# A change to a kernel

A Trainium2 kernel in raw Bass. Each change is traced through the code before it is run; then its result is given, and at the end why.

## The inputs

From the reference program:

~~~python
kernel_name = 'mk_adj_resnorm_d1_adj_r2_7becdf'
_drawn_inputs = setup_inputs
def setup_inputs(seed: int=0):
    np.random.seed(seed)
    _w = jnp.asarray
    def _rec_inputs():
        import jax
        import jax.numpy as jnp
        _gk = jax.random.key(seed)
        x = -0.0002928 + 1 * jax.random.normal(jax.random.fold_in(_gk, 1), (64, 128, 256), jnp.float32)
        _a = jax.random.bernoulli(jax.random.fold_in(_gk, 2), 0.125, (64, 128, 128))
        _a = jnp.logical_or(_a, jnp.swapaxes(_a, -1, -2))
        _a = jnp.logical_or(_a, jnp.eye(128, dtype=bool))
        adj = _a.astype(jnp.int32)
        return (x, adj)
    x, adj = _rec_inputs()
    def _L0_gnn_setup():
        import jax, jax.numpy as jnp
        import numpy as np
        L = 3
        D = 256
        B, N = (8, 512)
        EPS = 1e-05
        def layernorm(x, gamma, beta):
            mu = jnp.mean(x, axis=-1, keepdims=True)
            var = jnp.var(x, axis=-1, keepdims=True)
            return (x - mu) * jax.lax.rsqrt(var + EPS) * gamma + beta
        key = jax.random.key(seed)
        ks = jax.random.split(key, 12)
        s = 1.0 / np.sqrt(D)
        node_features = jax.random.normal(ks[0], (B, N, D), dtype=jnp.float32)
        adjacency_matrix = jax.random.randint(ks[1], (B, N, N), 0, 2, dtype=jnp.int32)
        return {'node_features': node_features, 'adjacency_matrix': adjacency_matrix, 'attn_w': jax.random.normal(ks[2], (L, 2 * D), dtype=jnp.float32) * (1.0 / np.sqrt(2 * D)), 'attn_b': jax.random.normal(ks[3], (L,), dtype=jnp.float32) * 0.01, 'W1': jax.random.normal(ks[4], (L, D, 4 * D), dtype=jnp.float32) * s, 'b1': jnp.zeros((L, 4 * D), dtype=jnp.float32), 'W2': jax.random.normal(ks[5], (L, 4 * D, D), dtype=jnp.float32) * (1.0 / np.sqrt(4 * D)), 'b2': jnp.zeros((L, D), dtype=jnp.float32), 'g1': jnp.ones((L, D), dtype=jnp.float32), 'beta1': jnp.zeros((L, D), dtype=jnp.float32), 'g2': jnp.ones((L, D), dtype=jnp.float32), 'beta2': jnp.zeros((L, D), dtype=jnp.float32)}
    _L0_gnn_all = _L0_gnn_setup()
    _L0_gnn_in = {k: v for k, v in _L0_gnn_all.items() if k in ('attn_w', 'attn_b', 'W1', 'b1', 'W2', 'b2', 'g1', 'beta1', 'g2', 'beta2')}
    del _L0_gnn_all
    return {'x': x, 'adj': adj, 'L0_gnn_attn_w': _L0_gnn_in['attn_w'], 'L0_gnn_attn_b': _L0_gnn_in['attn_b'], 'L0_gnn_W1': _L0_gnn_in['W1'], 'L0_gnn_b1': _L0_gnn_in['b1'], 'L0_gnn_W2': _L0_gnn_in['W2'], 'L0_gnn_b2': _L0_gnn_in['b2'], 'L0_gnn_g1': _L0_gnn_in['g1'], 'L0_gnn_beta1': _L0_gnn_in['beta1'], 'L0_gnn_g2': _L0_gnn_in['g2'], 'L0_gnn_beta2': _L0_gnn_in['beta2']}
def setup_inputs(seed=0):
    import zlib
    import numpy as np
    out = dict(_drawn_inputs(seed))
    spreads = {'L0_gnn_b1': (0.0, 0.1),
     'L0_gnn_b2': (0.0, 0.1),
     'L0_gnn_g1': (1.0, 0.2),
     'L0_gnn_beta1': (0.0, 0.1),
     'L0_gnn_g2': (1.0, 0.2),
     'L0_gnn_beta2': (0.0, 0.1)}
    factors = {'L0_gnn_attn_b': 64.0}
    for name, (base, spread) in spreads.items():
        noise = np.random.default_rng([zlib.crc32(name.encode()), seed]).standard_normal(out[name].shape)
        drawn = base * np.exp(spread * noise) if base else spread * noise
        out[name] = jnp.asarray(drawn.astype(out[name].dtype))
    for name, factor in factors.items():
        out[name] = (out[name] * factor).astype(out[name].dtype)
    return out
~~~

## The kernel

This version passes the check below. Parts that the changes do not touch are left out, as marked.

~~~python
from contextlib import ExitStack
import concourse.bass as bass
from concourse import mybir
ALU = mybir.AluOpType
ACT = mybir.ActivationFunctionType
F32 = mybir.dt.float32
F32R = mybir.dt.float32r
I32 = mybir.dt.int32
AX_X = mybir.AxisListType.X
P = 128
EPS = 1e-5
MASKED = 1e30
SLOPE = 0.2
def gnn_layers_resnorm_kernel(nc, x, adj, attn_w, attn_b, W1, b1, W2, b2, g1, beta1, g2, beta2, y_dram):
    B, N, D = x.shape
    L, _, F = W1.shape
    G = 4
    NG = B // G
    U = L * NG
    KD = D // P
    KF = F // P
    T = G * N
    GD = G * D
    Q = 32
    C = P // Q
    assert N == P and T == 512 and NG == 16 and KD == 2 and KF == 8
    with ExitStack() as ctx:
        def sb(name, shape, dt=F32):
            return ctx.enter_context(nc.sbuf_tensor(name, shape, dt))
        def psum(name, shape):
            return ctx.enter_context(nc.psum_tensor(name, shape, F32))
        def sem(name):
            return ctx.enter_context(nc.semaphore(name))
        X = sb("X", [P, B * D])
        w1_raw = sb("w1_raw", [P, KD, F])
        w2_raw = sb("w2_raw", [P, KF, D])
        w1_hi = sb("w1_hi", [P, KD, F], F32R)
        w1_lo = sb("w1_lo", [P, KD, F], F32R)
# ... lines 39 to 41 left out
        w1_parts = nc.dram_tensor("w1_parts", [L - 1, 2, KD * F // T, P, T], F32, kind="Internal").ap()
        w2_parts = nc.dram_tensor("w2_parts", [L - 1, 2, KF * D // T, P, T], F32, kind="Internal").ap()
        masks = nc.dram_tensor("masks", [NG, P, T], F32, kind="Internal").ap()
        z_parts = nc.dram_tensor("z_parts", [P, GD], F32, kind="Internal").ap()
# ... lines 46 to 48 left out
        bias_attn = sb("bias_attn", [P, L])
# ... lines 50 to 54 left out
        cols_raw = sb("cols_raw", [L * (KF + 2 * KD), P])
        cols = sb("cols", [P, L * (KF + 2 * KD)])
        b1_cols = cols[:, 0:L * KF].rearrange("p (l k) -> p l k", l=L)
        g1_cols = cols[:, L * KF:L * (KF + KD)].rearrange("p (l k) -> p l k", l=L)
        beta1_cols = cols[:, L * (KF + KD):L * (KF + 2 * KD)].rearrange("p (l k) -> p l k", l=L)
        table_junk = sb("table_junk", [P, 1])
        ident = sb("ident", [P, P])
        minus_half = sb("minus_half", [P, 2 * G])
        adj_in = sb("adj_in", [P, T], I32)
        adj_second = sb("adj_second", [P, T], I32)
        blocked = sb("blocked", [P, T])
        dot_junk = sb("dot_junk", [P, 2, D])
# ... lines 67 to 73 stand in the diff
        neg_max = sb("neg_max", [P, G])
        first_max = sb("first_max", [P, G])
        prob = sb("prob", [P, T])
        row_sum = sb("row_sum", [P, G])
# ... lines 78 to 80 left out
        x_hi = sb("x_hi", [P, GD], F32R)
        x_lo = sb("x_lo", [P, GD], F32R)
        res1 = sb("res1", [P, GD])
# ... lines 84 to 87 left out
        z1 = sb("z1", [P, GD])
        zt_raw = sb("zt_raw", [P, C, G * KD, Q])
        ht_hi = sb("ht_hi", [P, G * KD, N], F32R)
        ht_lo = sb("ht_lo", [P, G * KD, N], F32R)
        act_hi = sb("act_hi", [P, KF, T], F32R)
        act_lo = sb("act_lo", [P, KF, T], F32R)
        res2 = sb("res2", [P, GD])
# ... lines 95 to 106 left out
        ps_mlp = psum("ps_mlp", [P, 2, T])
        ps_hid = [psum(f"ps_hid{i}", [P, T]) for i in range(3)]
        ps_scores = psum("ps_scores", [P, T])
        cols_in = sem("cols_in")
        cols_mm = sem("cols_mm")
        cols_done = sem("cols_done")
        rows_in = sem("rows_in")
# ... lines 114 to 119 stand in the diff
        adj_landed = sem("adj_landed")
        adj_second_in = sem("adj_second_in")
        w1_in = sem("w1_in")
        w2_in = sem("w2_in")
# ... lines 124 to 137 left out
        dots_done = sem("dots_done")
        neg_si_done = sem("neg_si_done")
        sj_zeroed = sem("sj_zeroed")
        sj_blocks_done = sem("sj_blocks_done")
        sj_stored = sem("sj_stored")
        sj_in = sem("sj_in")
# ... lines 144 to 147 left out
        neg_scores_done = sem("neg_scores_done")
# ... lines 149 to 154 left out
        pt_done = sem("pt_done")
# ... lines 156 to 169 left out
        first_h_hi = sem("first_h_hi")
# ... lines 171 to 183 left out
        z2_done = sem("z2_done")
        x_step = sem("x_step")
# ... lines 186 to 207 left out
        PIECES = KD * F // T
# ... lines 209 to 212 left out
        def xg(u):
            return X[:, bass.ds(group(u) * GD, GD)]
        def xb(u, b):
            return X[:, bass.ds(group(u) * GD + b * D, D)]
# ... lines 217 to 220 left out
        def rows4(params, u):
            return params[:, bass.ds(layer(u), 1), :].broadcast_to([P, G, D])
        def col(params, u, c):
            return params[:, bass.ds(layer(u), 1), c]
        def mask_of(u):
# ... lines 226 to 231 stand in the diff
            return res1[:, :]
        def scores_of(u):
            if isinstance(u, int) and u == 2:
                return flat(zt_raw.rearrange("p c n q -> p c (n q)"))[:, 0:T]
# ... lines 236 to 242 left out
        def need(eng, semaphore, value):
            if not isinstance(value, int) or value > 0:
                eng.wait_ge(semaphore, value)
        def hold(eng, semaphore, value):
            need(eng, semaphore, value)
            if not isinstance(value, int):
                eng.sem_inc(held, 1)
        def run_steps(eng, start, first_step, step, finish):
# ... lines 251 to 270 left out
            step(U - 3, add=True, out=True, dots=False, scores=False)
            step(U - 2, add=True, out=True, dots=False, scores=False, mix=False, tail_shift=0)
# ... lines 273 to 275 left out
        def scale_x(eng, u):
            hold(eng, z2_done, G * u + G + 1)
            eng.tensor_tensor(by_graph(xg(u)), by_graph(xg(u)), rows4(g2_rows, u), ALU.mult).then_inc(x_step, 1)
        def shift_x(eng, u):
            hold(eng, x_step, 2 * u + 2)
            eng.tensor_tensor(by_graph(xg(u)), by_graph(xg(u)), rows4(beta2_rows, u), ALU.add).then_inc(x_step, 1)
        ctx.enter_context(nc.allow_non_contiguous_dma(reason="3072 small parameters go down the partitions, once"))
        block = ctx.enter_context(nc.Block())
        def rows_of(src, first=0, count=L):
            return src[first:first + count, :].rearrange("(o l) d -> o l d", o=1).broadcast_to([P, count, src.shape[1]])
        @block.sync
        def _(sp):
            def load_x(g, count, landed):
                sp.dma_start(X[:, g * GD:(g + count) * GD].rearrange("p (b d) -> p b d", b=count * G),
                             x[g * G:(g + count) * G, :, :].rearrange("b i d -> i b d")).then_inc(landed, 16)
# ... lines 291 to 327 left out
            def load_w1_halves(l):
                sp.wait_ge(piece_stored, 32 * 2 * PIECES * l)
                for half in range(2):
                    sp.wait_ge(hid_mm, KF * (l * NG - 1) + (half + 1) * KF // 2)
                    for part, tile in enumerate((w1_hi, w1_lo)):
                        sp.dma_start(tile[:, :, half * T:(half + 1) * T].bitcast(F32),
                                     w1_parts[l - 1, part, :, :, :].rearrange("(k h) p f -> h p k f", k=KD)[half]
                                     ).then_inc(w1_half_in[half], 16)
            def load_w2(l):
                sp.wait_ge(mlp_mm, 2 * l * NG)
                for part, tile in enumerate((w2_hi, w2_lo)):
                    sp.dma_start(flat(tile).rearrange("p (j f) -> p j f", f=T).bitcast(F32),
                                 w2_parts[l - 1, part, :, :, :].rearrange("j p f -> p j f")).then_inc(w2_parts_in, 16)
            def store_z(u):
                if not (isinstance(u, int) and u == 1):
# ... lines 343 to 345 left out
            def load_zt(u):
                hold(sp, z1_stored, 16 * u)
                hold(sp, ht_lo_done, u)
                if isinstance(u, int) and u == 1:
# ... lines 350 to 353 left out
                                 quarters[c]).then_inc(zt_in, 16)
            def store_sj(u):
                sp.wait_ge(sj_blocks_done, u - 1)
                sp.dma_start(sj_parts, sj_blocks[:, :]).then_inc(sj_stored, 16)
# ... lines 358 to 364 stand in the diff
                             sj_parts.rearrange("(o a s) r -> o a s r", o=1, a=C)[:, :, 0:G, :]
                             .rearrange("o a b r -> o a (b r)").broadcast_to([P, C, G * Q])).then_inc(sj_in, 16)
            def start():
                load_x(0, 1, x_in[0])
                load_adj(0)
                sp.wait_ge(x_in[0], 16)
                load_x(1, 1, x_in[1])
                load_adj(1)
                load_x(2, 1, x_in[2])
                sp.wait_ge(adj_landed, 16)
                load_adj(2)
                first = 0
                for src in (b1, g1, beta1):
                    count = L * src.shape[1] // P
# ... lines 379 to 385 stand in the diff
                    sp.dma_start(tile[:, 0:1, :], rows_of(src, 0, 1)).then_inc(rows_in, 16)
                load_x(3, 1, x_in[3])
                store_mask(0)
                store_mask(1)
                store_mask(2)
            def first_step():
                sp.wait_ge(adj_landed, 32)
                load_adj(4)
                load_x(4, 1, x_in[4])
# ... lines 395 to 398 left out
                for tile, src in ((wi_rows, attn_w[1:L, 0:D]), (wj_rows, attn_w[1:L, D:2 * D])):
                    sp.dma_start(tile[:, 1:L, :], src.rearrange("(o l) d -> o l d", o=1)
                                 .broadcast_to([P, L - 1, D])).then_inc(x_in[5], 16)
                spread_sj(3)
# ... lines 403 to 405 left out
                load_x(5, 3, x_in[5])
                spread_sj(4)
# ... lines 408 to 412 left out
            def step(t, dots=True, scores=True, mix=True, mlp=True, close=True, out=False,
# ... lines 414 to 417 left out
                if piece is not None and piece[0] == 1 and piece[1] == 1:
                    j = piece[2]
                    need(sp, x_late, 16 * j)
                    sp.dma_start(X[:, bass.ds(8 * GD + 2 * GD * j, 2 * GD)].rearrange("p (b d) -> p b d", b=2 * G),
                                 x[bass.ds(8 * G + 2 * G * j, 2 * G), :, :].rearrange("b i d -> i b d")).then_inc(x_late, 16)
                if add:
                    n = t - 1 - LAST
                    if not (isinstance(n, int) and n == 0):
# ... lines 426 to 478 left out
        def _(pool):
            def compare(u):
# ... lines 481 to 497 left out
                for b in range(G):
                    tok = slice(b * N, (b + 1) * N)
                    last = pool.affine_select(out=mask[:, tok], in_=mask[:, tok], compare_op=ALU.not_equal, fill=0.0,
                                              base=0, pattern=[[-1, N]], channel_multiplier=1)
                last.then_inc(blocked_done, 1)
# ... lines 503 to 522 left out
            def inverse_deviations(variances, means, scratch, exponents, norm_step, first):
# ... lines 524 to 526 left out
                pool.wait_ge(norm_step, first + 2)
                pool.tensor_tensor(rstd, var, exponents, ALU.pow).then_inc(norm_step, 1)
                pool.wait_ge(norm_step, first + 3)
# ... lines 530 to 544 left out
            def x_low_2():
                pool.wait_ge(x_hi_done, 3)
                pool.wait_ge(mix_mm, 4)
                pool.tensor_tensor(x_lo[:, :], xg(2), x_hi[:, :].bitcast(F32), ALU.subtract).then_inc(x_lo_done, 1)
            def shift_rows(first, count):
                part = slice(first, first + count)
# ... lines 551 to 561 left out
            def add_input(u):
                n = u - LAST
                hold(pool, x_step, 2 * u + 3)
                hold(pool, y_in, 16 * n + 16)
                if not (isinstance(n, int) and n == 0):
# ... lines 567 to 572 left out
            def last_deviations(norm, first, count=1):
                pair = slice(first, first + count)
                pool.wait_ge(last_moments_done[norm], first + count)
                pool.tensor_scalar(last_var[:, norm, pair], last_moments[:, norm, pair, 1], EPS, None, ALU.add
                                   ).then_inc(last_var_done[norm], 1)
                pool.wait_ge(last_var_done[norm], max(first, 1))
# ... lines 579 to 584 left out
            def shift_residual(u):
                pool.wait_ge(c1_done, 1 if isinstance(u, int) and u < 2 else 2)
                hold(pool, q_step, 2 * u + 1)
                pool.tensor_tensor(by_graph(xg(u)), by_graph(xg(u)), rows4(c1_rows, u), ALU.add
                                   ).then_inc(q_step, 1)
# ... lines 590 to 597 stand in the diff
                pool.wait_ge(norm_const, 1)
                compare(0)
                compare(1)
                compare(2)
# ... lines 602 to 604 left out
                pool.wait_ge(sj_blocks_done, 2)
# ... lines 606 to 624 left out
            def step(t, dots=True, scores=True, mix=True, mlp=True, close=True, out=False,
# ... lines 626 to 635 left out
                if ahead and add:
                    if scores:
# ... lines 638 to 663 left out
        def _(act):
            def x_high(u):
                need(act, mix_mm, 2 * u)
                need(act, x_lo_done, u)
                act.activation(x_hi[:, :], xg(u), ACT.Copy).then_inc(x_hi_done, 1)
# ... lines 669 to 677 left out
            def pt_high(u):
# ... lines 679 to 681 left out
                act.activation(pt_hi[:, :], ps_scores[:, :], ACT.Copy).then_inc(pt_hi_done, 1)
            def normalise(dst, src, first, done):
                for b in range(G):
                    act.activation(dst(b), src(b), ACT.Identity, bias=scratch[:, 3, first + b:first + b + 1],
                                   scale=scratch[:, 1, first + b:first + b + 1]).then_inc(done, 1)
# ... lines 687 to 694 left out
            def normalise2(u):
                act.wait_ge(norm_step, 4 * u + 16)
                normalise((lambda b: xb(u, b)), (lambda b: res2[:, b * D:(b + 1) * D]), G, z2_done)
            def first_h_high():
                act.wait_ge(zt_mm, 1)
                for k in range(KD):
                    act.activation(ht_hi[:, :, :].rearrange("p (b k) i -> p k b i", k=KD)[:, k],
                                   ps_mix[:, k, :].rearrange("p (b i) -> p b i", b=G), ACT.Identity,
                                   bias=col(beta1_cols, 0, k), scale=col(g1_cols, 0, k)
                                   ).then_inc((first_h_hi, ht_hi_done)[k], 1)
            def first_h_whole():
                act.wait_ge(first_h_hi, 1)
                act.wait_ge(ht_hi_done, 1)
                for k in range(KD):
                    act.activation(ps_mix[:, k, :], ps_mix[:, k, :], ACT.Identity, bias=col(beta1_cols, 0, k),
                                   scale=col(g1_cols, 0, k)).then_inc(ht_step, 1)
            def h_high(u):
                hold(act, zt_in, 16 * C * u)
                for k in range(KD):
                    part = zt_raw[:, :, :, :].rearrange("p a (b k) r -> p k a b r", k=KD)[:, k]
                    act.activation(part, part, ACT.Identity, bias=col(beta1_cols, u, k), scale=col(g1_cols, u, k)
# ... lines 716 to 718 left out
                hold(act, ht_step, KD * u + KD)
                act.activation(by_quarter(ht_hi), zt_raw[:, :, :, :].rearrange("p a n r -> p n a r"), ACT.Copy
                               ).then_inc(ht_hi_done, 1)
            def gelu(u, c):
                act.wait_ge(hid_mm, KF * u + c + 1)
                if c == 0:
                    need(act, mlp_mm, 2 * u)
                act.activation(ps_hid[c % 3][:, :], ps_hid[c % 3][:, :], ACT.Gelu, bias=col(b1_cols, u, c)
                               ).then_inc(gelu_done, 1)
                act.wait_ge(gelu_done, KF * u + c + 1)
                act.activation(act_hi[:, c, :], ps_hid[c % 3][:, :], ACT.Copy).then_inc(act_hi_done, 1)
            def load_table(func):
                act.activation(table_junk[:, 0:1], ident[:, 0:1], func)
            def start():
                for tile, src, landed in ((wj_rows, attn_w[0:1, D:2 * D], attn_in[0]),
                                          (wi_rows, attn_w[0:1, 0:D], attn_in[1])):
                    act.dma_start(tile[:, 0:1, :], src.rearrange("(o l) d -> o l d", o=1).broadcast_to([P, 1, D])
# ... lines 736 to 743 stand in the diff
                softmax_numerators(0)
                act.dma_start(w2_raw[:, :, :], W2[0, :, :].rearrange("(k p) d -> p k d", p=P)).then_inc(w2_in, 16)
                pt_high(0)
                act.wait_ge(w1_in, 16)
                act.activation(w1_hi[:, :, :], w1_raw[:, :, :], ACT.Copy).then_inc(w1_hi_done, 1)
                act.wait_ge(x_in[1], 16)
                x_high(1)
                act.wait_ge(cols_mm, 1)
# ... lines 752 to 757 stand in the diff
                softmax_numerators(1)
                first_h_whole()
                pt_high(1)
                softmax_numerators(2)
                load_table(ACT.Gelu)
            def first_step():
                for c in range(KF):
                    gelu(0, c)
                    if c == 1:
                        act.wait_ge(x_in[2], 16)
# ... lines 768 to 772 left out
                act.wait_ge(x_in[3], 16)
# ... lines 774 to 778 left out
            def step(t, dots=True, scores=True, mix=True, mlp=True, close=True, out=False,
                     piece=None, last_of=None, first_of=None, raw=None, update=True, before_last=False, ahead=True,
                     add=False, tail_load=False, tail_shift=None, known=False, kept=True):
                if mlp:
                    for c in range(KF):
                        gelu(t, c)
                        if scores and c == 1:
# ... lines 786 to 788 left out
                if scores:
# ... lines 790 to 794 left out
                if scores:
# ... lines 796 to 798 left out
            def finish():
                act.wait_ge(norm3_step, 4 * (U - 2 - LAST) + 4)
                for b in range(G):
                    act.activation(tail_b(0, b), tail_b(0, b), ACT.Identity, bias=scratch3[:, 3, b:b + 1],
                                   scale=scratch3[:, 1, b:b + 1]).then_inc(tail_y_done, 1)
            run_steps(act, start, first_step, step, finish)
        @block.vector
        def _(dve):
            def dots(u, which, first):
                weights, dot = (wi_rows, si_raw) if which == "si" else (wj_rows, neg_sj)
                if which == "sj" and isinstance(u, int) and u < 2:
                    dot = first_neg_sj[:, u, :]
                for b in range(G):
                    n = first + b
                    need(dve, dots_done, 2 * G * u + n - 1)
                    dve.scalar_tensor_tensor(dot_junk[:, n % 2, :], xb(u, b), -1.0, row(weights, u), ALU.mult,
                                             ALU.mult, accum_out=dot[:, b:b + 1]).then_inc(dots_done, 1)
            def weights_and_x(u, late):
                if isinstance(u, int) and u < 5:
                    dve.wait_ge(x_in[u], 16)
                else:
                    dve.wait_ge(x_in[5], 48)
                need(dve, x_late, 16 * late)
            def own_dots(u, first=0, late=0):
                weights_and_x(u, late)
                need(dve, neg_si_done, u)
                dots(u, "si", first)
            def source_dots(u, first=G, late=0):
                weights_and_x(u, late)
                if not (isinstance(u, int) and u < 3):
                    dve.wait_ge(sj_blocks_done, u - 2)
                dots(u, "sj", first)
                if not (isinstance(u, int) and u < 2):
# ... lines 832 to 837 stand in the diff
                if isinstance(u, int) and u == 0:
                    dve.wait_ge(bias_in, 16)
# ... lines 840 to 846 stand in the diff
                    dve.wait_ge(sj_in, 16 * (u - 1))
                if kept:
                    dve.wait_ge(mask_in, 16 * (u - NG + 1))
                else:
                    dve.wait_ge(blocked_done, u + 1)
                hold(dve, neg_si_done, u + 1)
                if not (isinstance(u, int) and u == 2):
                    need(dve, prob_done, G * u)
                scores = scores_of(u)
# ... lines 856 to 862 stand in the diff
                                                        sj_rows[:, :].rearrange("p (a b r) -> p b a r", b=G, a=C)[:, b],
                                                        neg_si[:, b:b + 1],
                                                        mask_of(u)[:, tok].rearrange("p (a r) -> p a r", a=C),
                                                        ALU.add, ALU.add)
                last.then_inc(neg_scores_done, 1)
            def leaky_minimum(u):
                scores = scores_of(u)
                dve.wait_ge(neg_scores_done, u + 1)
                dve.scalar_tensor_tensor(scores, scores, SLOPE, scores, ALU.mult, ALU.min).then_inc(leaky_done, 1)
                dve.wait_ge(leaky_done, u + 1)
                dst = first_max if isinstance(u, int) and u == 2 else neg_max
                dve.tensor_reduce(dst[:, :], by_graph(scores), AX_X, ALU.min).then_inc(neg_max_done, 1)
            def invert_sums(u):
                dve.wait_ge(prob_done, G * u + G)
                need(dve, res1_done, G * u)
                dve.reciprocal(row_inv[:, :], row_sum[:, :]).then_inc(row_inv_done, 1)
            def x_low(u):
                dve.wait_ge(x_hi_done, u + 1)
                need(dve, mix_mm, 2 * u)
                dve.tensor_tensor(x_lo[:, :], xg(u), x_hi[:, :].bitcast(F32), ALU.subtract).then_inc(x_lo_done, 1)
            def pt_low(u):
                dve.wait_ge(pt_hi_done, u + 1)
                need(dve, mix_mm, 2 * u)
                dve.tensor_tensor(pt_lo[:, :], ps_scores[:, :], pt_hi[:, :].bitcast(F32), ALU.subtract
                                  ).then_inc(pt_done, 1)
            def add_mix(u, i):
                if i == 0:
                    dve.wait_ge(row_inv_done, u + 1)
                    need(dve, z1_done, G * u)
                    if not (isinstance(u, int) and u < 4):
# ... lines 893 to 897 left out
            def statistics(n, first, src, src_done, per_src, stats, stats_done, moments_done, part):
                if part != 1:
                    need(dve, moments_done, G * n + first)
                for b in range(G // 2 if part == 1 else 0, G // 2 if part == 0 else G):
                    if b % (G // per_src) == 0:
                        (hold if per_src == 1 else need)(dve, src_done, per_src * n + b // (G // per_src) + 1)
# ... lines 904 to 924 left out
            def z_blocks(u):
# ... lines 926 to 929 left out
                dve.transpose(blocks_of(u).rearrange("p (c n r) -> p c n r", c=C, n=G * KD),
                              z1[:, :].rearrange("p (n c s) -> p c n s", n=G * KD, c=C)).then_inc(z1_blocks_done, 1)
# ... lines 932 to 935 left out
            def first_h_low():
                dve.wait_ge(first_h_hi, 1)
                dve.wait_ge(ht_hi_done, 1)
                dve.wait_ge(ht_step, KD)
# ... lines 940 to 943 left out
            def h_low(u):
                dve.wait_ge(ht_hi_done, u + 1)
                dve.wait_ge(hid_mm, KF * u)
                dve.tensor_tensor(by_quarter(ht_lo), zt_raw[:, :, :, :].rearrange("p a n r -> p n a r"),
                                  by_quarter(ht_hi).bitcast(F32), ALU.subtract).then_inc(ht_lo_done, 1)
# ... lines 949 to 954 left out
            def add_mlp(u):
                dve.wait_ge(q_step, 2 * u + 2)
                dve.wait_ge(z2_done, G * u + 1)
                if isinstance(u, int) and u == 0:
                    dve.wait_ge(z1_stored, 16)
                for i in range(2):
                    dve.wait_ge(mlp_mm, 2 * u + i + 1)
                    dve.tensor_tensor(res2[:, i * T:(i + 1) * T], ps_mlp[:, i, :],
                                      X[:, bass.ds(group(u) * GD + i * T, T)], ALU.add).then_inc(res2_done, 1)
# ... lines 964 to 974 left out
            def add_tail_input():
                dve.wait_ge(tail_in_done, 1)
                for b in range(G):
                    dve.wait_ge(tail_scaled, b + 1)
                    last = dve.scalar_tensor_tensor(tail_b(0, b), res2[:, b * D:(b + 1) * D],
                                                    scratch[:, 1, G + b:G + b + 1], tail_b(0, b), ALU.mult, ALU.add)
                last.then_inc(res3_done, 1)
            def last_graphs_added(first, count):
                src = ps_mix[:, 0, 0:D] if first == 3 else ps_mlp[:, first // 2, 0:count * D]
                dve.tensor_tensor(res2[:, first * D:(first + count) * D], src,
                                  X[:, bass.ds(group(U - 1) * GD + first * D, count * D)], ALU.add
# ... lines 986 to 991 left out
            def last_scale(b):
                dve.wait_ge(last_moments_done[0], b + 1)
                dve.scalar_tensor_tensor(res2[:, b * D:(b + 1) * D], res2[:, b * D:(b + 1) * D],
                                         last_moments[:, 0, b, 0:1], row(g2_rows, U - 1), ALU.subtract, ALU.mult
                                         ).then_inc(last_scaled, 1)
            def last_input(b):
                dve.wait_ge(last_scaled, b + 1)
                dve.wait_ge(last_rstd_done[0], max(b, 1))
                dve.scalar_tensor_tensor(tail_b(1, b), res2[:, b * D:(b + 1) * D], last_rstd[:, 0, b:b + 1],
# ... lines 1001 to 1004 left out
            def last_normalise(b):
                dve.wait_ge(last_rstd_done[1], max(b, 1))
                dve.tensor_scalar(tail_b(1, b), tail_b(1, b), last_moments[:, 1, b, 0:1], last_rstd[:, 1, b:b + 1],
                                  ALU.subtract, ALU.mult).then_inc(last_y_done[b // 2], 1)
# ... lines 1009 to 1013 left out
            def start():
# ... lines 1015 to 1018 left out
                source_dots(0, 0)
                dve.wait_ge(attn_in[1], 16)
                own_dots(0, G)
                own_scores(0, G)
# ... lines 1023 to 1046 stand in the diff
                invert_sums(1)
                first_h_low()
                pt_low(1)
                source_dots(3, 0)
            def first_step():
# ... lines 1052 to 1063 left out
                own_dots(3, G)
                own_scores(3, G)
# ... lines 1066 to 1079 left out
                own_dots(4)
                first_shifts(2)
                source_dots(4)
                own_scores(4)
# ... lines 1084 to 1166 left out
            def finish():
# ... lines 1168 to 1176 left out
                for b in range(2):
                    last_statistics(0, b, res2[:, b * D:(b + 1) * D])
# ... lines 1179 to 1185 left out
                last_statistics(0, 2, res2[:, 2 * D:3 * D])
# ... lines 1187 to 1198 left out
                last_statistics(0, 3, res2[:, 3 * D:4 * D])
# ... lines 1200 to 1211 left out
        def _(pe):
            def split_product(dst, products, done=None):
                last = None
                for n, (stationary, moving) in enumerate(products):
                    last = pe.matmul(dst, stationary, moving, start=(n == 0), stop=(n == len(products) - 1))
# ... lines 1217 to 1228 stand in the diff
                    pe.wait_ge(neg_scores_done, u + 1)
                else:
                    pe.wait_ge(pt_done, u)
                for b in range(G):
                    last = pe.transpose(ps_scores[:, b * N:(b + 1) * N], prob[:, b * N:(b + 1) * N], ident[:, :])
                last.then_inc(pt_mm, 1)
            def mix_neighbours(u):
                pe.wait_ge(pt_done, u + 1)
                pe.wait_ge(x_lo_done, u + 1)
                if isinstance(u, int) and u == 1:
                    pe.wait_ge(ht_lo_done, 1)
                else:
                    need(pe, res1_done, G * u)
                for b in range(G):
                    tok, feat = slice(b * N, (b + 1) * N), slice(b * D, (b + 1) * D)
                    split_product(ps_mix[:, b // 2, (b % 2) * D:(b % 2 + 1) * D],
                                  [(pt_hi[:, tok], x_hi[:, feat]), (pt_hi[:, tok], x_lo[:, feat]),
                                   (pt_lo[:, tok], x_hi[:, feat])],
                                  mix_mm if b % 2 else None)
            def transpose_first_z():
                pe.wait_ge(res1_done, G)
                for b in range(G):
                    pe.wait_ge(z1_done, b + 1)
                    for k in range(KD):
                        last = pe.transpose(ps_mix[:, k, b * N:(b + 1) * N], z1[:, b * D + k * P:b * D + (k + 1) * P],
                                            ident[:, :])
                last.then_inc(zt_mm, 1)
            def first_product(u, c, first_of=None):
                cols = slice(c * P, (c + 1) * P)
                dst = ps_hid[c % 3][:, :]
                def moving(tile, k):
                    return tile[:, :, :].rearrange("p (b k) i -> p k b i", k=KD)[:, k]
                if isinstance(u, int) and u == 0 and c == KF // 2:
# ... lines 1262 to 1266 left out
                need(pe, act_lo_done, KF * u + max(c - 2, 0))
                for n, w in enumerate((w1_hi, w1_lo)):
                    for k in range(KD):
# ... lines 1270 to 1272 left out
                for k in range(KD):
                    last = pe.matmul(dst, w1_hi[:, k, cols], moving(ht_lo, k), start=False, stop=(k == KD - 1))
                last.then_inc(hid_mm, 1)
            def first_pair():
# ... lines 1277 to 1279 left out
                for dst, cols in pairs:
                    for n, w in enumerate((w1_hi, w1_lo)):
                        for k in range(KD):
# ... lines 1283 to 1290 left out
                for dst, cols in pairs:
                    for k in range(KD):
                        last = pe.matmul(dst, w1_hi[:, k, cols], moving(ht_lo, k), start=False, stop=(k == KD - 1))
                    last.then_inc(hid_mm, 1)
            def second_product(u, b, first_of=None):
                tok = slice(b * N, (b + 1) * N)
                dst = ps_mlp[:, b // 2, (b % 2) * D:(b % 2 + 1) * D]
                if b == 3 and isinstance(u, int) and u == U - 1:
                    pe.wait_ge(res1_done, G * U)
                    dst = ps_mix[:, 0, 0:D]
                if b == 0:
                    if isinstance(u, int) and u == 0:
# ... lines 1303 to 1306 left out
                    need(pe, res2_done, 2 * u)
                for c in range(KF):
                    if b == 0:
                        pe.wait_ge(act_hi_done, KF * u + c + 1)
                    pe.matmul(dst, act_hi[:, c, tok], w2_hi[:, c, :], start=(c == 0), stop=False)
                    pe.matmul(dst, act_hi[:, c, tok], w2_lo[:, c, :], start=False, stop=False)
                for c in range(KF):
                    if b == 0:
                        pe.wait_ge(act_lo_done, KF * u + c + 1)
                    last = pe.matmul(dst, act_lo[:, c, tok], w2_hi[:, c, :], start=False, stop=(c == KF - 1))
                if b % 2:
                    last.then_inc(mlp_mm, 1)
                elif b == 2 and isinstance(u, int) and u == U - 1:
# ... lines 1320 to 1333 stand in the diff
                for c in range(2, KF):
                    first_product(0, c)
                    if c == 2:
                        mix_neighbours(1)
                    if c == 3:
# ... lines 1339 to 1345 left out
            def step(t, dots=True, scores=True, mix=True, mlp=True, close=True, out=False,
# ... lines 1347 to 1357 left out
                if scores:
# ... lines 1359 to 1385 left out
~~~

## The check

Each version is built for the chip and then run in the instruction-level simulator with its race detector on. The run must end, and the outputs must be finite and agree with the reference within bounds. A version can fail by a data race, a semaphore race, a deadlock, NaN or inf, wrong values, a read of memory that it has not written, or a refusal by the build. The simulator fills memory that was never written with NaN and refuses most reads of bytes that still belong to an earlier tile.

## Change 1, to the kernel above

~~~diff
--- before.py
+++ after.py
@@ -67,7 +67,9 @@
         si_raw = sb("si_raw", [P, G])
         neg_si = sb("neg_si", [P, G])
         neg_sj = sb("neg_sj", [P, Q])
-        first_neg_sj = sb("first_neg_sj", [P, 2, G])
+        first_neg_sj = sb("first_neg_sj", [P, 3, G])
+        attn_raw = sb("attn_raw", [2 * KD, P])
+        attn_cols = sb("attn_cols", [P, 2 * KD])
         sj_blocks = sb("sj_blocks", [P, Q])
         sj_rows = sb("sj_rows", [P, T])
         neg_scores = sb("neg_scores", [P, T])
@@ -114,6 +116,12 @@
         rows_late = sem("rows_late")
         attn_in = [sem("attn_in_sj"), sem("attn_in_si")]
         bias_in = sem("bias_in")
+        attn_raw_in = sem("attn_raw_in")
+        attn_cols_mm = sem("attn_cols_mm")
+        attn_cols_done = sem("attn_cols_done")
+        xt_mm = sem("xt_mm")
+        xt_done = [sem("xt_done_1"), sem("xt_done_2")]
+        first_dots_mm = sem("first_dots_mm")
         compared = sem("compared")
         x_in = [sem(f"x_in_{g}") for g in range(5)] + [sem("x_in_5_7")]
         x_late = sem("x_late")
@@ -226,6 +234,12 @@
             if isinstance(u, int) and u in (1, 2):
                 return res2[:, (u - 1) * T:u * T]
             return blocked[:, :]
+        def xt_of(u):
+            return X[:, (7 + u) * GD:(8 + u) * GD].rearrange("p (k t) -> p k t", k=KD)
+        def first_dots_of(u):
+            return ps_hid[2 - u][:, 0:2 * G].rearrange("p (b w) -> p w b", b=G)
+        def spread_of(u):
+            return ps_mlp[:, 0, :] if u == 2 else ps_scores[:, :]
         def blocks_of(u):
             if isinstance(u, int) and u in (1, 2):
                 return res2[:, :] if u == 1 else flat(w1_raw)[:, 0:GD]
@@ -358,7 +372,7 @@
             def spread_sj(u, stored=False):
                 if not stored:
                     store_sj(u)
-                if not (isinstance(u, int) and u == 2):
+                if not (isinstance(u, int) and u == 3):
                     hold(sp, neg_scores_done, u)
                 hold(sp, sj_stored, 16 * (u - 1))
                 sp.dma_start(sj_rows[:, :].rearrange("p (a n) -> p a n", a=C),
@@ -379,7 +393,6 @@
                     sp.dma_start(cols_raw[first:first + count, :], src.rearrange("l (k p) -> (l k) p", p=P)
                                  ).then_inc(cols_in, 16)
                     first += count
-                spread_sj(2)
                 sp.wait_ge(adj_second_in, 16)
                 load_adj(3)
                 for tile, src in ((c1_rows, beta1), (b2_rows, b2), (g1_rows, g1)):
@@ -590,8 +603,9 @@
             def start():
                 pool.memset(ident[:, :], 0.0).then_inc(ident_done, 1)
                 pool.memset(minus_half[:, :], -0.5).then_inc(norm_const, 1)
-                for i, free in enumerate((z2_done, x_step)):
-                    pool.memset(res2[:, i:i + 1], 0.0).then_inc(free, 1)
+                for i, (free, count) in enumerate(((z2_done, 1), (x_step, 1), (sj_blocks_done, 1), (sj_stored, 16),
+                                                   (sj_in, 16))):
+                    pool.memset(res2[:, i:i + 1], 0.0).then_inc(free, count)
                 pool.wait_ge(ident_done, 1)
                 pool.affine_select(out=ident[:, :], in_=ident[:, :], compare_op=ALU.not_equal, fill=1.0, base=0,
                                    pattern=[[-1, P]], channel_multiplier=1).then_inc(ident_done, 1)
@@ -736,8 +750,12 @@
                                   ).then_inc(landed, 16)
                 act.dma_start(bias_attn[:, :], attn_b.rearrange("(o l) -> o l", o=1).broadcast_to([P, L])
                               ).then_inc(bias_in, 16)
+                act.dma_start(attn_raw[:, :], attn_w[0:1, :].rearrange("o (r p) -> (o r) p", p=P)
+                              ).then_inc(attn_raw_in, 16)
                 act.wait_ge(ident_done, 2)
                 load_table(ACT.Exp)
+                act.wait_ge(attn_cols_mm, 1)
+                act.activation(attn_cols[:, :], ps_hid[2][:, 0:2 * KD], ACT.Copy, scale=-1.0).then_inc(attn_cols_done, 1)
                 act.wait_ge(x_in[0], 16)
                 x_high(0)
                 act.dma_start(w1_raw[:, :, :], W1[0, :, :].rearrange("(k p) f -> p k f", p=P)).then_inc(w1_in, 16)
@@ -752,6 +770,8 @@
                 act.activation(cols[:, :], ps_hid[2][:, 0:L * (KF + 2 * KD)], ACT.Copy).then_inc(cols_done, 1)
                 act.wait_ge(w2_in, 16)
                 act.activation(w2_hi[:, :, :], w2_raw[:, :, :], ACT.Copy).then_inc(w2_hi_done, 1)
+                act.wait_ge(xt_mm, 2)
+                act.activation(xt_of(2), ps_mlp[:, :, :], ACT.Copy).then_inc(xt_done[1], 1)
                 normalise1(0)
                 act.wait_ge(cols_done, 1)
                 first_h_high()
@@ -832,6 +852,17 @@
                     dve.wait_ge(dots_done, 2 * G * u + first + G)
                     need(dve, sj_stored, 16 * (u - 2))
                     dve.transpose(sj_blocks[:, :], neg_sj[:, :]).then_inc(sj_blocks_done, 1)
+            def first_xt():
+                dve.wait_ge(xt_mm, 1)
+                dve.tensor_copy(xt_of(1), ps_mlp[:, :, :]).then_inc(xt_done[0], 1)
+            def first_source(u):
+                dve.wait_ge(first_dots_mm, u)
+                dve.tensor_copy(first_neg_sj[:, u, :], first_dots_of(u)[:, 1, :]).then_inc(dots_done, 2 * G)
+            def first_own_scores(u):
+                dve.wait_ge(first_dots_mm, u)
+                dve.wait_ge(neg_scores_done, u)
+                dve.tensor_scalar(neg_si[:, :], first_dots_of(u)[:, 0, :], bias_attn[:, 0:1], None, ALU.subtract
+                                  ).then_inc(neg_si_done, 1)
             def own_scores(u, first=0):
                 dve.wait_ge(dots_done, 2 * G * u + first + G)
                 need(dve, neg_scores_done, u)
@@ -840,7 +871,7 @@
                 dve.tensor_scalar(neg_si[:, :], si_raw[:, :], bias_attn[:, bass.ds(layer(u), 1)], None, ALU.subtract
                                   ).then_inc(neg_si_done, 1)
             def masked_scores(u, kept=False):
-                first = isinstance(u, int) and u < 2
+                first = isinstance(u, int) and u < 3
                 if first:
                     dve.wait_ge(scores_mm, u + 1)
                 else:
@@ -856,7 +887,7 @@
                 for b in range(G):
                     tok = slice(b * N, (b + 1) * N)
                     if first:
-                        last = dve.scalar_tensor_tensor(scores[:, tok], ps_scores[:, tok], neg_si[:, b:b + 1],
+                        last = dve.scalar_tensor_tensor(scores[:, tok], spread_of(u)[:, tok], neg_si[:, b:b + 1],
                                                         mask_of(u)[:, tok], ALU.add, ALU.add)
                     else:
                         last = dve.scalar_tensor_tensor(scores[:, tok].rearrange("p (a r) -> p a r", a=C),
@@ -1023,24 +1054,23 @@
                 masked_scores(0)
                 leaky_minimum(0)
                 x_low(0)
-                source_dots(1, 0)
+                first_xt()
                 invert_sums(0)
                 pt_low(0)
-                source_dots(2, -G)
+                first_source(1)
                 add_mix(0, 0)
                 statistics1(0, 0)
                 add_mix(0, 1)
                 statistics1(0, 1)
                 aggregate1(0)
                 first_deviations(0)
-                own_dots(1, 2 * G)
-                own_scores(1, 2 * G)
+                first_own_scores(1)
                 masked_scores(1)
                 first_shifts(0)
                 leaky_minimum(1)
                 split_w1()
-                own_dots(2, G)
-                own_scores(2, G)
+                first_source(2)
+                first_own_scores(2)
                 x_low(1)
                 masked_scores(2)
                 leaky_minimum(2)
@@ -1217,12 +1247,33 @@
                 if done is not None:
                     last.then_inc(done, 1)
             def spread_scores(u):
-                pe.wait_ge(dots_done, (G, 3 * G)[u])
-                need(pe, pt_done, u)
-                for b in range(G):
-                    last = pe.transpose(ps_scores[:, b * N:(b + 1) * N], first_neg_sj[:, u, b:b + 1].broadcast_to([P, N]),
+                pe.wait_ge(dots_done, (G, 4 * G, 6 * G)[u])
+                if u == 2:
+                    pe.wait_ge(xt_done[1], 1)
+                else:
+                    need(pe, pt_done, u)
+                for b in range(G):
+                    last = pe.transpose(spread_of(u)[:, b * N:(b + 1) * N], first_neg_sj[:, u, b:b + 1].broadcast_to([P, N]),
                                         ident[:, :])
                 last.then_inc(scores_mm, 1)
+            def turn_x(u):
+                pe.wait_ge(x_in[u], 16)
+                if u == 2:
+                    pe.wait_ge(xt_done[0], 1)
+                for b in range(G):
+                    for k in range(KD):
+                        last = pe.transpose(ps_mlp[:, k, b * N:(b + 1) * N], X[:, u * GD + b * D + k * P:u * GD + b * D + (k + 1) * P],
+                                            ident[:, :])
+                last.then_inc(xt_mm, 1)
+            def first_dots(u):
+                pe.wait_ge(attn_cols_done, 1)
+                pe.wait_ge(xt_done[u - 1], 1)
+                by_part = attn_cols[:, :].rearrange("p (w k) -> p k w", k=KD)
+                for b in range(G):
+                    for k in range(KD):
+                        last = pe.matmul(ps_hid[2 - u][:, 2 * b:2 * b + 2], xt_of(u)[:, k, b * N:(b + 1) * N], by_part[:, k],
+                                         start=(k == 0), stop=(k == KD - 1))
+                last.then_inc(first_dots_mm, 1)
             def transpose_probs(u):
                 pe.wait_ge(prob_done, G * u + G)
                 if isinstance(u, int) and u < 2:
@@ -1320,14 +1371,22 @@
                     last.then_inc(last_mlp_2, 1)
             def start():
                 pe.wait_ge(ident_done, 2)
+                pe.wait_ge(attn_raw_in, 16)
+                pe.transpose(ps_hid[2][:, 0:2 * KD], attn_raw[:, :], ident[0:2 * KD, 0:2 * KD]).then_inc(attn_cols_mm, 1)
                 spread_scores(0)
+                turn_x(1)
                 transpose_probs(0)
+                first_dots(1)
                 mix_neighbours(0)
                 spread_scores(1)
+                turn_x(2)
                 pe.wait_ge(cols_in, 16 * N_COLS)
+                pe.wait_ge(attn_cols_done, 1)
                 count = L * (KF + 2 * KD)
                 pe.transpose(ps_hid[2][:, 0:count], cols_raw[:, :], ident[0:count, 0:count]).then_inc(cols_mm, 1)
                 transpose_first_z()
+                first_dots(2)
+                spread_scores(2)
             def first_step():
                 first_pair()
                 pe.wait_ge(cols_done, 1)
~~~

### Trace

1. Hunks in order.
 - Buffers: `first_neg_sj` grows to 3; `attn_raw` [4,128] and `attn_cols` [128,4] are new.
 - Semaphores: six names for attn, xt and dots.
 - Views: `xt_of(u)` is X columns 8·GD or 9·GD; `first_dots_of(u)` is `ps_hid[2-u][:,0:8]`; `spread_of(2)` is `ps_mlp` bank 0.
 - Sync: `spread_sj(2)` leaves, and the exemption moves to u == 3.
 - Pool: three more memsets pre-increment `sj_blocks_done`, `sj_stored` and `sj_in`.
 - Scalar: one DMA, the `attn_cols` copy and the `xt_of(2)` copy.
 - Vector: `first_xt`, `first_source` and `first_own_scores` replace the dots of u = 1, 2; `masked_scores` treats u < 3 as first.
 - Tensor: `turn_x`, `first_dots`, one early transpose, and `spread_scores(2)`.

2. Are the values right? `attn_raw` row r holds attn_w[0, 128r:128r+128], so r = w·2+k, with w = 0 own and w = 1 source. The copy with `scale=-1.0` gives negated columns. `by_part[:, k]` is [128,2] with step 2. `turn_x` puts X of graph b, half k, transposed at [:, k, b·128]; the copy keeps that shape (2×512 = 1024 = GD). `first_dots` contracts over 128 features for k = 0, 1 with `start=(k == 0)`. Each graph's group of two finishes before the next graph's start clears the bank's bits, and the next graph uses other columns. Output column 2b+w matches `"p (b w) -> p w b"`. Own minus `bias_attn[:, 0:1]` equals the old -si - bias. The values agree.

3. Does `dots_done` keep its count? `source_dots(0, 0)` gives 4, `own_dots(0, G)` 8, `first_source(1)` adds 8 for 16, `first_source(2)` adds 8 for 24. `spread_scores` waits 4, 16, 24. `source_dots(3, 0)` then needs 24+n-1, which 24 meets for n = 0. The count closes. Whether the builder accepts an increment of 8 on a compute instruction is not settled by printed lines.

4. Does removing u = 2's block exchange break later waits? The old u = 2 left `sj_blocks_done` 1, `sj_stored` 16, `sj_in` 16. Pool now supplies exactly these. For u = 3, Vector waits `sj_blocks_done` 1 and `sj_stored` 16, then transposes to reach 2. Sync waits 2, stores to reach 32, holds 32, and loads `sj_rows` so `sj_in` reaches 32; `masked_scores(3)` waits 16·2. Each of those thresholds needs both contributions, and the DMA follows the waits on 16. With u == 3 exempt from `neg_scores_done`, `sj_rows` has no earlier reader, because `masked_scores(2)` no longer reads it. These close.

5. Is X at 8·GD free? Early loads are groups 0 to 7. The late load writes 8·GD+2·GD·j in `step`. By then Sync has run `spread_sj(4)`, which holds `neg_scores_done` 4. Vector's increments there follow `first_source(2)`, which waited `first_dots_mm` 2, after Tensor's reads of both `xt_of` areas. Closed.

6. `ps_mlp`: `turn_x(1)` writes it, Vector copies (`xt_done[0]`), `turn_x(2)` waits that, Scalar copies (`xt_done[1]`), and `spread_scores(2)` waits that before writing bank 0. `masked_scores(2)` reads it as the single PSUM tensor. The next writer, `second_product(0, 0)`, waits `act_hi_done` 1. Scalar reaches `gelu(0, 0)` only after `softmax_numerators(2)`, which uses the minimum that follows `masked_scores(2)`; its wait lines are left out. Nothing suspicious shows.

7. Is there a cycle? Tensor runs turn 1, probs 0, dots 1, mix 0, spread 1, turn 2, cols, first z, dots 2, spread 2. Vector reaches `first_xt` before `invert_sums(0)`; `first_source(1)` follows `pt_low(0)` and needs dots 1, which waits only `xt_done[0]` and `attn_cols_done`. `first_source(2)` needs dots 2, behind `transpose_first_z`, whose `z1_done` comes from Scalar after `xt_mm` 2, already given before `cols_mm`. No cycle shows.

8. `ps_hid[2]`: the early transpose is read by Scalar, and the cols transpose waits `attn_cols_done`. `ps_hid[1]`: dots 1 is read by `first_source(1)` and `first_own_scores(1)`, both before `first_source(2)` on the in-order Vector queue. Tensor waits 24 in `spread_scores(2)` before it can go further, which covers both reads.

9. `ps_hid[0]`: who may overwrite dots 2? It is read twice: by `first_source(2)`, which increments `dots_done` to 24, and by the next Vector instruction, `first_own_scores(2)`, through `first_dots_of(u)[:, 0, :]`, which increments `neg_si_done` to 3. Tensor's next work after `spread_scores(2)` is `first_pair`. The loop after it begins at c = 2 and `gelu(0, 0)` reads `ps_hid[0]`, so `first_pair` writes `ps_hid[0]` and `ps_hid[1]`. The wait on 24 covers the first read only.

10. Can some other wait cover the second read? The first products use `w1_hi`, `w1_lo` and, by the shape of the loops, `ht_hi`. `w1_hi` comes from Scalar. `w1_lo` comes from `split_w1`, which stands before `first_source(2)`. `ht_hi` is from `first_h_high`, issued right after `normalise1(0)`, with no dependence on u = 2's own scores. `ht_lo` would cover it, since `first_h_low` follows `first_own_scores(2)`, but the `ht_lo` products form a separate later loop. `mix_neighbours(1)` needs `pt_done` 2, so `transpose_probs(1)` must lie in the left-out lines of `first_pair`; it waits `prob_done` 8, which depends on `leaky_minimum(1)`, again before the second read. `neg_scores_done` 3 and `x_lo_done` 2 are met later on Tensor. Lines 1277 to 1279 and 1283 to 1290 are left out, so an unusual wait there cannot be excluded, but no need of the old kernel would put one on u = 2's own scores.

11. What does that mean on the machine? Four transposes into `ps_mlp` separate the wait on 24 from the first matmul into `ps_hid[0]`, and the Vector read is short, so values would probably survive. Time is not an order. The Trainium skill, on its PSUM page, says a TensorE write and a VectorE read of one bank and quadrant need a semaphore between them. A detector of unordered accesses would see this pair.

12. Weighing: arithmetic, counts, the removed exchange, X reuse and `ps_mlp` close or show no fault. The remaining fault is the read of `ps_hid[0]` by `first_own_scores(2)` against `first_pair`'s opening matmul, released by the increment of the previous instruction. The likeliest result is a reported data race; the left-out waits of `first_pair` leave some room for a pass.

Verdict before the run: it fails with a data race (chance of passing: 27 in 100).

### Result

The version failed with a data race.

~~~text
PsumBankConflict: PSUM bank conflict (core 0): PE WRITE(ps_hid0) and the earlier DVE READ(ps_hid0) both use PSUM bank 4, partitions 0-31, and nothing orders them: the earlier instruction is DVE instruction #47 and engine PE is only synchronized with DVE instructions through #46.
Prior Instruction I-4962 : DVE TensorScalarPtr wait:S[neg_scores_done]>=2 out=[dt.float32@neg_si_set:[[4, 128], [1, 4]]] in=[dt.float32@ps_hid0_set:[[512, 128], [2, 4]], dt.float32@bias_attn_set:[[3, 128], [1, 1]]] op0=AluOpType.subtract reverse0=False op1=AluOpType.bypass reverse1=False apply_transpose=False is_tensor_scalar_addr=False is_scalar_tensor_tensor=False is_tensor_tensor_scan=False negate_second_output=False  update:S[neg_si_done]++1
Current Instruction I-9355 :  PE Matmult wait:S[first_h_hi]>=1 out=[dt.float32@ps_hid0_set:[[512, 128], [1, 512]]] in=[dt.float32r@ht_hi_set:[[1024, 128], [256, 4], [1, 128]], dt.float32r@w1_hi_set:[[2048, 128], [1, 128]]] start_tensor_calc=True stop_tensor_calc=False tile_size=(128, 128) tile_position=(0, 0) 
~~~

## Trying a fix

Step 9 found it: DVE #47, reading `ps_hid0` after `neg_scores_done` 2, is `first_own_scores(2)`; Tensor is synchronized through #46, `first_source(2)`. Tensor must wait for `neg_si_done` 3 before `first_pair`. The other printed `ps_hid` reads are already covered.

~~~diff
--- before.py
+++ after.py
@@ -1388,4 +1388,5 @@
                 first_dots(2)
                 spread_scores(2)
+                pe.wait_ge(neg_si_done, 3)
             def first_step():
                 first_pair()
~~~

The three own-score subtractions raise `neg_si_done` to 3, so the wait orders both reads of `ps_hid[0]` before Tensor's overwrite. It adds no cycle: the third subtraction needs `first_dots_mm` 2 and `neg_scores_done` 2, both served earlier. Later increments follow on the same Vector queue. The main risk is a second conflict hidden by this one, for example on `ps_mlp` or the reused part of X, where some ordering rests on left-out lines. Chance of passing: 84 in 100.

The patched version passed the check.

The run confirms that a wait on the subtract's increment ends the conflict, and no second fault showed, though the patched version was not run on a chip. The patch cures the fault. It gives up the overlap of `first_pair` with the subtract. "Tensor must wait for `neg_si_done` 3" is too strong: putting `first_own_scores(2)` before `first_source(2)` on Vector would let the existing wait on 24 cover both reads; that order was not run.

## Why change 1 failed

The rule that decides the case comes from the message and the Trainium skill's PSUM page: engines are kept apart by bank and quadrant through semaphores.

Before the change no Vector read of dots touched this bank. Those results went to SBUF buffers, `si_raw`, `first_neg_sj` and, for u = 2, `neg_sj`, so no wait for such a read was needed.

On a chip the four transposes probably let the read finish first, but nothing guarantees it (not run).

The trace in hindsight. Steps 9 and 10 decided it, and they hold. The result settles step 3's doubt, since the build accepted the increment of 2 * G on Vector, and step 10's, since no wait ahead of `first_pair`'s opening matmul covers the second read. It also confirms step 9's inference that `first_pair` writes `ps_hid[0]`. Step 10's placement of `transpose_probs(1)` in left-out lines was an inference that the run does not test, and the wait for `neg_scores_done` 3 that it places later on Tensor stands in no printed line. Step 6 leaned on unprinted waits of `softmax_numerators(2)`, and the patched version's pass agrees with it.

To carry over. When a change parks results in a borrowed PSUM bank and another engine reads them in more than one instruction, check that the bank's next writer is ordered after the last read, not only after the first.
